# Rework of the column-exponential path and re-timing of the mask, cast and tail steps in the GAT kernel's prologue

A Trainium2 kernel in raw Bass, reviewed for correctness before it was run.

## The reference

~~~python
import numpy as np
import jax
import jax.numpy as jnp
def _softmax(x, axis=-1):
    return jax.nn.softmax(x, axis=axis)
def _gelu(x):
    return jax.nn.gelu(x, approximate=True)
def _silu(x):
    return jax.nn.silu(x)
def _sigmoid(x):
    return jax.nn.sigmoid(x)
def _layernorm(x, axis=-1, eps=1e-5):
    m = jnp.mean(x, axis=axis, keepdims=True)
    v = jnp.var(x, axis=axis, keepdims=True)
    return (x - m) / jnp.sqrt(v + eps)
def _scatter_add(tgt, idx, src, axis=0):
    return tgt.at[idx].add(src)
def _segment_sum(src, seg, n):
    return jax.ops.segment_sum(src, seg, n)
kernel_name = 'mk_adj_preln_d1_adj_256_5315cd'
def setup_inputs(seed: int = 0):
    np.random.seed(seed)
    _w = jnp.asarray
    def _rec_inputs():
        import jax
        import jax.numpy as jnp
        _gk = jax.random.key(seed)
        x = -0.0005207 + 1.001 * jax.random.normal(jax.random.fold_in(_gk, 1), (8192, 256), jnp.float32)
        _a = jax.random.bernoulli(jax.random.fold_in(_gk, 2), 0.00390625, (8192, 8192))
        adj = _a.astype(jnp.int32)
        return x, adj
    x, adj = _rec_inputs()
    def _L0_gnn_setup():
        import jax, jax.numpy as jnp
        import numpy as np
        N, F_IN, F_OUT = (8192, 256, 256)
        ALPHA = 0.2
        NEG = -9000000000000000.0
        key = jax.random.key(seed)
        k1, k2, k3, k4, k5 = jax.random.split(key, 5)
        h = jax.random.normal(k1, (N, F_IN), dtype=jnp.float32)
        adj = jax.random.randint(k2, (N, N), 0, 2, dtype=jnp.int32)
        W_w = jax.random.normal(k3, (F_IN, F_OUT), dtype=jnp.float32) / np.sqrt(F_IN)
        W_b = jax.random.normal(k4, (F_OUT,), dtype=jnp.float32) * 0.01
        a = jax.random.normal(k5, (2 * F_OUT, 1), dtype=jnp.float32) / np.sqrt(2 * F_OUT)
        return {'h': h, 'adj': adj, 'W_w': W_w, 'W_b': W_b, 'a': a}
    _L0_gnn_all = _L0_gnn_setup()
    _L0_gnn_in = {k: v for k, v in _L0_gnn_all.items() if k in ('W_w', 'W_b', 'a', )}
    del _L0_gnn_all
    return {
        "x": x,
        "adj": adj,
        "L0_gnn_W_w": _L0_gnn_in["W_w"],
        "L0_gnn_W_b": _L0_gnn_in["W_b"],
        "L0_gnn_a": _L0_gnn_in["a"],
    }
def reference(x, adj, L0_gnn_W_w, L0_gnn_W_b, L0_gnn_a):
    import jax
    import jax.numpy as jnp
    def _L0_gnn_ref(h, adj, W_w, W_b, a):
        import jax, jax.numpy as jnp
        import numpy as np
        N, F_IN, F_OUT = (8192, 256, 256)
        ALPHA = 0.2
        NEG = -9000000000000000.0
        Wh = h @ W_w + W_b
        a1 = a[:F_OUT, 0]
        a2 = a[F_OUT:, 0]
        e = jax.nn.leaky_relu((Wh @ a1)[:, None] + (Wh @ a2)[None, :], negative_slope=ALPHA)
        attention = jnp.where(adj > 0, e, NEG)
        attention = jax.nn.softmax(attention, axis=1)
        h_prime = attention @ Wh
        return h_prime
    h = jnp.maximum(_layernorm(x, axis=-1), 0.0)
    x = x + _L0_gnn_ref(h, adj, L0_gnn_W_w, L0_gnn_W_b, L0_gnn_a)
    return x
_drawn_inputs = setup_inputs
def setup_inputs(seed=0):
    import zlib
    import numpy as np
    out = dict(_drawn_inputs(seed))
    spreads = {}
    factors = {'L0_gnn_W_b': 6.633}
    for name, (base, spread) in spreads.items():
        noise = np.random.default_rng([zlib.crc32(name.encode()), seed]).standard_normal(out[name].shape)
        drawn = base * np.exp(spread * noise) if base else spread * noise
        out[name] = jnp.asarray(drawn.astype(out[name].dtype))
    for name, factor in factors.items():
        out[name] = (out[name] * factor).astype(out[name].dtype)
    return out
~~~

## The kernel before

This version passed the check below.

~~~python
import concourse.bass as bass
from concourse import mybir
from contextlib import ExitStack
F32 = mybir.dt.float32
F16 = mybir.dt.float16
BF16 = mybir.dt.bfloat16
I32 = mybir.dt.int32
ALU = mybir.AluOpType
ACT = mybir.ActivationFunctionType
AX = mybir.AxisListType
RMAX = bass.bass_isa.ReduceOp.max
RADD = bass.bass_isa.ReduceOp.add
P = 128
QP = 32
NQ = P // QP
SLOPE = 0.2
EPS = 1e-5
EXPONENT = 0x7F800000
HEADROOM = 2.0 ** 11
def walk(eng, lo, hi, cuts, body):
    edges = [lo] + [c for c in sorted(set(cuts)) if lo < c < hi] + [hi]
    for at, until in zip(edges, edges[1:]):
        yield at
        if until - at == 1:
            body(at, at)
        else:
            with eng.Fori(at, until) as pair:
                body(pair, at)
def gat_layer(nc, x, adj, W_w, W_b, a, out):
    N, F = x.shape
    F1 = F + 1
    F2 = F + 2
    SLOT = F2
    JQ = N // NQ
    NB = JQ // QP
    G = 8
    NG = NB // G
    R = 2 * P
    NSB = N // R
    NR = N // P
    SQ = NSB // NQ
    KF = F // P
    XG = 16
    SPT = 4
    AHEAD = 3
    NP = NB // 2
    NK = NB // XG
    GP = XG // 2
    LAG = GP + 3
    LOW = LAG + 1
    x_cols = x.rearrange("(a b c) f -> a c b f", a=NQ, b=NB)
    x_rows = x.rearrange("(s e m) f -> s m e f", e=2, m=P)
    out_rows = out.rearrange("(s e m) f -> s m e f", e=2, m=P)
    adj_v = adj.rearrange("(s q r) (a g j) -> s a g r q j", q=R // QP, r=QP, a=NQ, g=NG)
    srow = nc.dram_tensor("neg_s_rows", [NQ, SQ * R], F32)
    srow_by_block = srow.ap().rearrange("a (w i) -> (a w) i", w=SQ)
    ctx = ExitStack()
    with ctx:
        def sb(name, shape, dt):
            return ctx.enter_context(nc.sbuf_tensor(name, shape, dt))
        def sem(name):
            return ctx.enter_context(nc.semaphore(name))
        X = sb("X", [P, NB, 4 * SLOT], F16)
        Xp = X[:, :, :].rearrange("p b (k f) -> p b k f", k=4)
        Xw = X[:, :, :].bitcast(F32)
        x_in = Xw[:, :, 0:F]
        wh_s_t = Xw[:, :, F2:2 * F2]
        wh = Xw[:, :, F2:F2 + F]
        wh_one = Xw[:, :, F2:F2 + F1]
        s_in = Xw[:, :, F2 + F]
        t_in = Xw[:, :, F2 + F1]
        flat_hi_0 = sb("flat_hi_0", [P, AHEAD, F2], F16)
        def flat_hi(b, first=False):
            return flat_hi_0[:, b, 0:F1] if first else Xp[:, b - AHEAD, 3, 0:F1]
        nat = sb("adj_rows", [P, 2, R // QP, G * QP], I32)
        rows16 = sb("adj_rows16", [P, 2, 4, G * QP, 2], BF16)
        cols16 = sb("adj_cols16", [P, G, R], BF16)
        side = sb("side", [P, G, R], BF16)
        masks = sb("masks", [P, 4, 2, G, R], BF16)
        neg_s = sb("neg_s", [P, R], F32)
        neg_s_stage = sb("neg_s_stage", [P, R], F32)
        part = sb("part", [P, 2, 2, F1], F32)
        xres = sb("xres", [P, 2, F], F32)
        res = sb("res", [P, 2, F], F32)
        den = sb("den", [P, 4, 2], F32)
        sum_wh = sb("sum_wh", [P, F], F32)
        t_j = sb("t_j", [P, NB], F32)
        p_j = sb("p_j", [P, NB], F32)
        c_j = sb("c_j", [P, 2, NB], F32)
        uv = sb("uv", [P, 2, NR], F32)
        ext = sb("ext", [P, 1], F32)
        top = sb("top", [P, 1], F32)
        sc = sb("sc", [P, 12], F32)
        power = sb("power", [P, XG + 2], F32)
        sq = sc[:, 2:4]
        norm_w, norm_wa2 = sc[:, 2:3], sc[:, 3:4]
        wh_bound, x_bound, half_scale = sc[:, 4:5], sc[:, 6:7], sc[:, 7:8]
        reach, t_min = sc[:, 5:6], sc[:, 8:9]
        free = masks[:, :, :, :, :].rearrange("p n k b r -> p (n k b r)").bitcast(F32)
        def carve(at, *shape):
            size = 1
            for d in shape:
                size *= d
            v = free[:, at:at + size]
            if len(shape) == 2:
                v = v.rearrange("p (a b) -> p a b", a=shape[0])
            if len(shape) == 3:
                v = v.rearrange("p (a b c) -> p a b c", a=shape[0], b=shape[1])
            return v, at + size
        SLOTW = 2 * G * R // 2
        a_row, at = carve(0, 2, F)
        prod, at = carve(at, F)
        st, at = carve(at, XG, 6)
        mv, at = carve(at, XG, 2)
        rstd, at = carve(at, NB)
        shift, at = carve(at, NB)
        Wx, at = carve(at, KF, F2)
        bias, at = carve(at, F2)
        t_c, at = carve(at, NB)
        neg_sj, at = carve(at, NB)
        two_over_p, at = carve(at, NB)
        assert at <= SLOTW
        h, at = carve(SLOTW, 2, F)
        hT, at = carve(at, 2, F)
        ident, at = carve(at, P)
        wh_sum, at = carve(at, 2, F)
        ones, at = carve(at, P)
        guard, at = carve(at, 2, NR)
        s_i, at = carve(at, NR)
        quad, at = carve(at, NQ)
        assert at <= 2 * SLOTW
        diag, at = carve(2 * SLOTW, SQ * R)
        wsq, _ = carve(2 * SLOTW, KF, F2)
        srow_sb, at = carve(3 * SLOTW, SQ * R)
        assert at <= 4 * SLOTW
        acc = [[ctx.enter_context(nc.psum_tensor(f"acc{e}{k}", [P, 512], F32)) for k in range(2)]
               for e in range(2)]
        ps = [ctx.enter_context(nc.psum_tensor(f"ps{i}", [P, 512], F32)) for i in range(4)]
        ps_hT, ps_wh = ps[0:2], ps[2:4]
        s_par = sem("params_loaded")
        s_x = [sem(f"x_loaded{k}") for k in range(NB // XG)]
        s_nat = [sem(f"adj_loaded{k}") for k in range(2)]
        s_srow = sem("neg_s_rows_stored")
        s_stage = sem("neg_s_staged")
        s_xres = sem("xres_loaded")
        s_out = sem("out_stored")
        s_ident = sem("ident_step")
        s_wsq = sem("w_squares_ready")
        s_wsq_ps = sem("w_squares_in_psum")
        s_wsq_f = sem("w_squares_scaled")
        s_wnorm = sem("w_norms_ready")
        s_bound = sem("t_bound_ready")
        s_reach = sem("reach_ready")
        s_wsum_ps = sem("sum_wh_in_psum")
        s_wsum = sem("sum_wh_ready")
        s_ns0_ps = sem("first_neg_s_in_psum")
        s_ext = sem("extremes_ready")
        s_top = sem("extremes_of_all_ready")
        s_uvx = sem("row_exponents_ready")
        s_uv = sem("row_factors_ready")
        s_chain = sem("vector_chain")
        s_bn = sem("bn_step")
        s_var = sem("variance_ready")
        s_rstd = sem("rstd_ready")
        s_norm = sem("norm_factors_ready")
        s_diag = sem("diag_ready")
        s_srow_ps = sem("neg_s_rows_in_psum")
        s_scol_ps = sem("neg_s_columns_in_psum")
        s_srow_sb = sem("neg_s_rows_ready")
        s_si = sem("s_i_ready")
        s_dt = sem("t_shifted")
        s_exp = sem("column_exps_ready")
        s_c = sem("column_factors_ready")
        s_h = sem("h_ready")
        s_ht = sem("h_transposed")
        s_hT = sem("hT_ready")
        s_whp = sem("wh_in_psum")
        s_wh = sem("wh_ready")
        s_sum = sem("wh_summed")
        s_hi1 = [sem(f"steep_hi_ready{k}") for k in range(2)]
        s_hi2 = sem("flat_hi_ready")
        s_lo1 = sem("steep_lo_ready")
        s_X = sem("X_ready")
        s_relu = sem("adj_read")
        s_cast = sem("adj_cast")
        s_tr = sem("adj_transposed")
        s_side = sem("side_ready")
        s_m = sem("masks_ready")
        s_ns = sem("neg_s_ready")
        s_mul = sem("half_unit_multiplied")
        s_ev = [sem(f"acc{e}_evacuated") for e in range(2)]
        s_epi = sem("epilogue_step")
        s_res = sem("res_ready")
        EPI = 7
        block = ctx.enter_context(nc.Block())
        @block.sync
        def _(sp):
            for k in range(KF):
                sp.dma_start(Wx[:, k, 0:F], W_w[k * P:(k + 1) * P, :]).then_inc(s_par, 16)
            sp.dma_start(bias[:, 0:F], W_b.rearrange("(o f) -> o f", o=1).broadcast_to([P, F])).then_inc(s_par, 16)
            for k in range(2):
                sp.dma_start(a_row[:, k, :], a[k * F:(k + 1) * F, :].rearrange("f o -> o f").broadcast_to([P, F])).then_inc(s_par, 16)
            for k in range(NB // XG):
                for q in range(NQ):
                    sp.dma_start(x_in[QP * q:QP * (q + 1), k * XG:(k + 1) * XG, :],
                                 x_cols[q, :, k * XG:(k + 1) * XG, :]).then_inc(s_x[k], 16)
            def load_adj(sblk, g):
                for q in range(NQ):
                    sp.dma_start(nat[QP * q:QP * (q + 1), g % 2, :, :], adj_v[sblk, q, g]).then_inc(s_nat[g % 2], 16)
            def stage_neg_s(sblk):
                sp.dma_start(neg_s_stage[:, :], srow_by_block[bass.ds(sblk, 1), :].broadcast_to([P, R])).then_inc(s_stage, 16)
            def load_xres(sblk):
                sp.dma_start(xres[:, :, :], x_rows[sblk]).then_inc(s_xres, 16)
            def store(sblk):
                sp.dma_start(out_rows[sblk], res[:, :, :]).then_inc(s_out, 16)
            for g in range(NG):
                if g >= 2:
                    sp.wait_ge(s_relu, 2 * (g - 1))
                load_adj(0, g)
                if g == 1:
                    sp.wait_ge(s_srow_sb, NK)
                    sp.dma_start(srow.ap(), srow_sb[0:NQ, :]).then_inc(s_srow, 16)
                    sp.wait_ge(s_srow, 16)
                if g == 6:
                    load_xres(0)
            with sp.Fori(1, NSB) as s:
                for g in range(NG):
                    sp.wait_ge(s_relu, 2 * NG * s + 2 * (g - 1))
                    load_adj(s, g)
                    if g == 0:
                        sp.wait_ge(s_ns, s)
                        stage_neg_s(s)
                    if g == 5:
                        sp.wait_ge(s_res, s)
                        store(s - 1)
                sp.wait_ge(s_out, 16 * s)
                load_xres(s)
            sp.wait_ge(s_res, NSB)
            store(NSB - 1)
            sp.wait_ge(s_out, 16 * NSB)
        @block.gpsimd
        def _(pool):
            nc.gpsimd.memset(ident[:, :], 0.0).then_inc(s_ident, 1)
            pool.wait_ge(s_ident, 1)
            nc.gpsimd.affine_select(out=ident[:, :], in_=ident[:, :], compare_op=ALU.not_equal, fill=1.0, base=0,
                                    pattern=[[-1, P]], channel_multiplier=1).then_inc(s_ident, 1)
            nc.gpsimd.memset(power[:, 0:XG], -0.5).then_inc(s_ident, 1)
            nc.gpsimd.memset(power[:, XG:XG + 2], 0.5).then_inc(s_ident, 1)
            pool.wait_ge(s_ident, 4)
            def root(k):
                pool.wait_ge(s_var, k + 1)
                v = rstd[:, k * XG:(k + 1) * XG]
                nc.gpsimd.tensor_tensor(v, v, power[:, 0:XG], ALU.pow).then_inc(s_rstd, 1)
            root(0)
            pool.wait_ge(s_wsq_f, 1)
            nc.gpsimd.tensor_tensor(sq, sq, power[:, XG:XG + 2], ALU.pow).then_inc(s_wnorm, 1)
            for pair in range(NP + LAG):
                if pair * SPT % XG == 0 and 0 < pair * SPT // XG < NK:
                    root(pair * SPT // XG)
                if pair >= LAG:
                    b = 2 * (pair - LAG) + 1
                    pool.wait_ge(s_c, b // XG + 1)
                    nc.gpsimd.tensor_scalar(Xp[:, b, 0, 0:F1], wh_one[:, b, :], c_j[:, 0, b:b + 1], None,
                                            ALU.mult).then_inc(s_hi1[1], 1)
                if pair < NP:
                    for k in range(2):
                        b = 2 * pair + k
                        pool.wait_ge(s_wh, b + 1)
                        if pair == 0:
                            nc.gpsimd.tensor_copy(wh_sum[:, k, :], wh[:, b, :]).then_inc(s_sum, 1)
                        else:
                            pool.wait_ge(s_sum, b - 1)
                            nc.gpsimd.tensor_tensor(wh_sum[:, k, :], wh_sum[:, k, :], wh[:, b, :], ALU.add).then_inc(s_sum, 1)
                if pair == NP + 1:
                    pool.wait_ge(s_ext, 1)
                    nc.gpsimd.partition_all_reduce(top[:, :], ext[:, :], P, RMAX).then_inc(s_top, 1)
        @block.scalar
        def _(act):
            act.wait_ge(s_chain, 1 + 2 * KF)
            nc.scalar.activation(wsq, Wx, ACT.Square).then_inc(s_wsq, 1)
            act.wait_ge(s_norm, 1)
            def normalise(b, k, first):
                if not first:
                    act.wait_ge(s_ht, b - 1)
                nc.scalar.activation(h[:, k, :], x_in[:, b, :], ACT.Relu, scale=rstd[:, bass.ds(b, 1)],
                                     bias=shift[:, bass.ds(b, 1)]).then_inc(s_h, 1)
            def copy_hT(b, k, first):
                act.wait_ge(s_ht, b + 1)
                if not first:
                    act.wait_ge(s_whp, b - 1)
                nc.scalar.copy(hT[:, k, :], ps_hT[k][:, 0:F]).then_inc(s_hT, 1)
            def exps(k):
                act.wait_ge(s_dt, k + 1)
                cols = slice(k * XG, (k + 1) * XG)
                nc.scalar.activation(c_j[:, 0, cols], t_c[:, cols], ACT.Exp)
                nc.scalar.activation(c_j[:, 1, cols], t_c[:, cols], ACT.Exp, scale=SLOPE)
                nc.scalar.activation(p_j[:, cols], t_c[:, cols], ACT.Exp, scale=1.0 - SLOPE).then_inc(s_exp, 1)
            def copy_s(k):
                act.wait_ge(s_srow_ps, k + 1)
                nc.scalar.copy(srow_sb[0:NQ, 512 * k:512 * (k + 1)], acc[1][0][0:NQ, :]).then_inc(s_srow_sb, 1)
                if k == 0:
                    act.wait_ge(s_ns0_ps, 1)
                    nc.scalar.copy(neg_s[:, :], acc[1][1][:, 0:R]).then_inc(s_ns, 1)
                if k == NK - 1:
                    act.wait_ge(s_scol_ps, NK)
                    s_cols = acc[0][0][:, 0:NR].rearrange("p (w e a) -> p a w e", e=2, a=NQ)
                    for q in range(NQ):
                        nc.scalar.mul(s_i[:, q * 2 * SQ:(q + 1) * 2 * SQ].rearrange("p (w e) -> p w e", e=2),
                                      s_cols[:, q, :, :], -1.0).then_inc(s_si, 1)
            def steep_high(q):
                nc.scalar.mul(Xp[:, 2 * q, 0, 0:F1], wh_one[:, 2 * q, :],
                              c_j[:, 0, bass.ds(2 * q, 1)]).then_inc(s_hi1[0], 1)
            def flat_high(q, at):
                for k in range(2):
                    b = 2 * q + k
                    first = 2 * at + k < AHEAD
                    if not first:
                        act.wait_ge(s_X, b - AHEAD + 1)
                    nc.scalar.mul(flat_hi(b, first), wh_one[:, b, :], c_j[:, 1, bass.ds(b, 1)]).then_inc(s_hi2, 1)
            def cast(n, g, first):
                act.wait_ge(s_nat[g % 2], NQ * 8 * n + NQ * 8 * (2 - g % 2))
                if not first:
                    act.wait_ge(s_tr, n - 1)
                for e in range(2):
                    nc.scalar.activation(rows16[:, g % 2, :, :, e], nat[:, g % 2, 4 * e:4 * e + 4, :],
                                         ACT.Relu).then_inc(s_relu, 1)
                act.wait_ge(s_relu, 2 * n + 2)
                flat = rows16[:, g % 2].rearrange("p q j e -> p (q j e)")
                nc.scalar.sign(flat, flat).then_inc(s_cast, 1)
            def turn(pair, at):
                if at < NP:
                    for k in range(2):
                        if at + k < NP:
                            normalise(2 * pair + k + 1, (k + 1) % 2, at == 0 and k == 0)
                        copy_hT(2 * pair + k, k, at == 0)
                        if k == 0 and at >= LAG:
                            steep_high(pair - LAG)
                elif at >= LAG:
                    steep_high(pair - LAG)
                if at >= LAG:
                    flat_high(pair - LAG, at - LAG)
            normalise(0, 0, True)
            cuts = [1, 2, NP - 1, NP, LAG, LAG + 1, LAG + 2, LAG + 4, NP + 4, NP + 7]
            for k in range(NK):
                cuts += [k * GP - 1, (k + 1) * GP + 2, (k + 1) * GP + 3]
            for at in walk(act, 0, NP + LAG, cuts, turn):
                k, due = at // GP, at % GP
                if due == GP - 1 and k + 1 < NK:
                    act.wait_ge(s_norm, k + 2)
                if at == 2:
                    act.wait_ge(s_wnorm, 1)
                    nc.scalar.activation(reach, norm_wa2, ACT.Exp, scale=2.0 * SLOPE).then_inc(s_reach, 1)
                if due == 2 and 1 <= k:
                    exps(k - 1)
                if due == 3 and 1 <= k:
                    act.wait_ge(s_c, k)
                    copy_s(k - 1)
                if at == LAG + 4:
                    cast(0, 0, True)
                    cast(1, 1, True)
                if at == NP + 4:
                    act.wait_ge(s_wsum_ps, 1)
                    nc.scalar.copy(sum_wh[:, :], acc[0][1][:, 0:F]).then_inc(s_wsum, 1)
                    act.wait_ge(s_uvx, 1)
                    nc.scalar.activation(uv[:, :, :], uv[:, :, :], ACT.Exp).then_inc(s_uv, 1)
                    cast(2, 2, False)
                if at == NP + 7:
                    cast(3, 3, False)
            def evacuate(sblk):
                for e in range(2):
                    act.wait_ge(s_mul, 2 * NG * sblk + 2 * NG - 1 + e)
                    for k in range(2):
                        nc.scalar.mul(part[:, e, k, :], acc[e][k][:, 0:F1],
                                      uv[:, k, bass.ds(2 * sblk + e, 1)]).then_inc(s_ev[e], 1)
            for g in range(4, NG):
                cast(g, g, False)
            with act.Fori(1, NSB) as s:
                for g in range(NG):
                    cast(NG * s + g, g, False)
                    if g == 1:
                        evacuate(s - 1)
            evacuate(NSB - 1)
        @block.vector
        def _(dve):
            steps = [0]
            def step(ins):
                steps[0] += 1
                ins.then_inc(s_chain, 1)
                dve.wait_ge(s_chain, steps[0])
            step(nc.vector.memset(ones, 1.0))
            dve.wait_ge(s_par, 16 * (KF + 3))
            for k in range(KF):
                for n in range(2):
                    step(nc.vector.tensor_tensor_reduce(out=prod[:, :], in0=Wx[:, k, 0:F], in1=a_row[:, n, :],
                                                        scale=1.0, scalar=0.0, op0=ALU.mult, op1=ALU.add,
                                                        accum_out=Wx[:, k, F + n:F + n + 1]))
            def stats(b, n):
                nc.vector.bn_stats(st[:, n, :], x_in[:, b, :]).then_inc(s_bn, 1)
            def variance(k):
                cols = slice(k * XG, (k + 1) * XG)
                dve.wait_ge(s_bn, (k + 1) * XG)
                for n in range(XG):
                    ins = nc.vector.bn_aggr(mv[:, n, :], st[:, n, :])
                step(ins)
                nc.vector.tensor_scalar(rstd[:, cols], mv[:, :, 1], EPS, None, ALU.add).then_inc(s_var, 1)
            def norm(k):
                cols = slice(k * XG, (k + 1) * XG)
                dve.wait_ge(s_rstd, k + 1)
                ins = nc.vector.scalar_tensor_tensor(out=shift[:, cols], in0=mv[:, :, 0], scalar=-1.0, in1=rstd[:, cols],
                                                     op0=ALU.mult, op1=ALU.mult)
                ins.then_inc(s_norm, 1)
                dve.wait_ge(s_norm, k + 1)
            def add_bias(b, k):
                dve.wait_ge(s_whp, b + 1)
                nc.vector.tensor_tensor(wh_s_t[:, b, :], ps_wh[k][:, 0:F2], bias[:, :], ALU.add).then_inc(s_wh, 1)
            dg = diag.rearrange("p (w q r e) -> p w q r e", w=SQ, q=4, e=2)
            ns = neg_sj.rearrange("p (w e q) -> p w q e", w=SQ, e=2)
            def shift_t(k):
                cols = slice(k * XG, (k + 1) * XG)
                dve.wait_ge(s_wh, (k + 1) * XG)
                step(nc.vector.tensor_copy(t_j[:, cols], t_in[:, cols]))
                nc.vector.tensor_scalar(t_c[:, cols], t_j[:, cols], t_min, None, ALU.subtract).then_inc(s_dt, 1)
                step(nc.vector.tensor_scalar(neg_sj[:, cols], s_in[:, cols], -1.0, None, ALU.mult))
                step(nc.vector.memset(s_in[:, cols], 1.0))
                for w in range(k * SQ // NK, (k + 1) * SQ // NK):
                    ins = nc.vector.tensor_tensor(dg[:, w], prod[:, 0:QP].unsqueeze(1).unsqueeze(3).broadcast_to([P, 4, QP, 2]),
                                                  ns[:, w].unsqueeze(2).broadcast_to([P, 4, QP, 2]), ALU.mult)
                ins.then_inc(s_diag, 1)
            def column_factors(k):
                cols = slice(k * XG, (k + 1) * XG)
                p, ip = p_j[:, cols], two_over_p[:, cols]
                dve.wait_ge(s_exp, k + 1)
                step(nc.vector.tensor_scalar(p, p, 1.0, None, ALU.max))
                step(nc.vector.tensor_scalar(p.bitcast(I32), p.bitcast(I32), EXPONENT, None, ALU.bitwise_and))
                step(nc.vector.tensor_scalar(ip.bitcast(I32), p.bitcast(I32), EXPONENT, None, ALU.bitwise_xor))
                step(nc.vector.tensor_scalar(c_j[:, 1, cols], c_j[:, 1, cols], half_scale, 2.0, ALU.mult, ALU.mult))
                nc.vector.scalar_tensor_tensor(out=c_j[:, 0, cols], in0=c_j[:, 0, cols], scalar=half_scale,
                                               in1=ip, op0=ALU.mult, op1=ALU.mult).then_inc(s_c, 1)
            def row_exponents():
                dve.wait_ge(s_top, 1)
                dve.wait_ge(s_si, NQ)
                step(nc.vector.tensor_scalar(guard[:, 0, :], s_i, top[:, 0:1], None, ALU.add))
                step(nc.vector.scalar_tensor_tensor(out=guard[:, 1, :], in0=guard[:, 0, :], scalar=SLOPE,
                                                    in1=guard[:, 0, :], op0=ALU.mult, op1=ALU.max))
                step(nc.vector.tensor_scalar(s_i, s_i, t_min, None, ALU.add))
                step(nc.vector.scalar_tensor_tensor(out=uv[:, 0, :], in0=s_i, scalar=1.0, in1=guard[:, 1, :],
                                                    op0=ALU.mult, op1=ALU.subtract))
                ins = nc.vector.scalar_tensor_tensor(out=uv[:, 1, :], in0=s_i, scalar=SLOPE, in1=guard[:, 1, :],
                                                     op0=ALU.mult, op1=ALU.subtract)
                ins.then_inc(s_uvx, 1)
                dve.wait_ge(s_uvx, 1)
            def unit_masks(n, g, first_use):
                slot = g % 4
                dve.wait_ge(s_cast, n + 1)
                dve.wait_ge(s_m, 2 * n)
                src = rows16[:, g % 2].rearrange("p q j e -> p q (j e)").bitcast(I32)
                nc.vector.transpose(cols16[:, :, :].rearrange("p b i -> p (b i)").bitcast(I32)
                                    .rearrange("p (b q r) -> p q b r", b=G, q=4),
                                    src.rearrange("p q (b c) -> p q b c", b=G)).then_inc(s_tr, 1)
                if not first_use:
                    dve.wait_ge(s_mul, 2 * n - 6)
                for b in range(G):
                    col = slice(g * G + b, g * G + b + 1)
                    ins = nc.vector.tensor_scalar(side[:, b, :], neg_s[:, :], t_j[:, col], p_j[:, col],
                                                  ALU.is_lt, ALU.mult)
                ins.then_inc(s_side, 1)
                dve.wait_ge(s_tr, n + 1)
                dve.wait_ge(s_side, n + 1)
                nc.vector.tensor_tensor(masks[:, slot, 0], side[:, :, :], cols16[:, :, :], ALU.mult).then_inc(s_m, 1)
                nc.vector.tensor_tensor(masks[:, slot, 1], cols16[:, :, :], side[:, :, :], ALU.is_gt).then_inc(s_m, 1)
            def steep_low(b):
                nc.vector.scalar_tensor_tensor(out=Xp[:, b, 1, 0:F1], in0=wh_one[:, b, :], scalar=c_j[:, 0, bass.ds(b, 1)],
                                               in1=Xp[:, b, 0, 0:F1], op0=ALU.mult, op1=ALU.subtract).then_inc(s_lo1, 1)
            def flat_low(b, first):
                dve.wait_ge(s_hi2, b + 1)
                dve.wait_ge(s_lo1, b + 1)
                nc.vector.scalar_tensor_tensor(out=Xp[:, b, 2, 0:F1], in0=wh_one[:, b, :], scalar=c_j[:, 1, bass.ds(b, 1)],
                                               in1=flat_hi(b, first), op0=ALU.mult, op1=ALU.subtract).then_inc(s_X, 1)
            def finish(sblk):
                base = EPI * sblk
                for e in range(2):
                    dve.wait_ge(s_ev[e], 2 * sblk + 4)
                total = part[:, :, 0, :]
                nc.vector.tensor_tensor(total, part[:, :, 0, :], part[:, :, 1, :], ALU.add).then_inc(s_epi, 1)
                dve.wait_ge(s_epi, base + 1)
                nc.vector.tensor_scalar(den[:, 0, :], part[:, :, 0, F], 0.0, None, ALU.is_equal).then_inc(s_epi, 1)
                dve.wait_ge(s_epi, base + 2)
                nc.vector.scalar_tensor_tensor(out=den[:, 1, :], in0=den[:, 0, :], scalar=float(N), in1=part[:, :, 0, F],
                                               op0=ALU.mult, op1=ALU.add).then_inc(s_epi, 1)
                dve.wait_ge(s_epi, base + 3)
                nc.vector.reciprocal(den[:, 2, :], den[:, 1, :]).then_inc(s_epi, 1)
                dve.wait_ge(s_epi, base + 4)
                nc.vector.tensor_tensor(den[:, 3, :], den[:, 0, :], den[:, 2, :], ALU.mult).then_inc(s_epi, 1)
                dve.wait_ge(s_xres, 16 * sblk + 16)
                for e in range(2):
                    ins = nc.vector.scalar_tensor_tensor(out=res[:, e, :], in0=part[:, e, 0, 0:F], scalar=den[:, 2, e:e + 1],
                                                         in1=xres[:, e, :], op0=ALU.mult, op1=ALU.add)
                ins.then_inc(s_epi, 1)
                dve.wait_ge(s_epi, base + 6)
                for e in range(2):
                    ins = nc.vector.scalar_tensor_tensor(out=res[:, e, :], in0=sum_wh[:, :], scalar=den[:, 3, e:e + 1],
                                                         in1=res[:, e, :], op0=ALU.mult, op1=ALU.add)
                    ins.then_inc(s_epi if e == 0 else s_res, 1)
            def spread_neg_s(sblk):
                dve.wait_ge(s_stage, 16 * sblk)
                nc.vector.tensor_copy(neg_s[:, :], neg_s_stage[:, :]).then_inc(s_ns, 1)
                dve.wait_ge(s_ns, sblk + 1)
            def turn(pair, at):
                if at >= LOW:
                    q = pair - LOW
                    for n in range(2):
                        dve.wait_ge(s_hi1[n], q + 1)
                        steep_low(2 * q + n)
                    for n in range(2):
                        flat_low(2 * q + n, 2 * (at - LOW) + n < AHEAD)
                if at < NP:
                    for n in range(2):
                        add_bias(2 * pair + n, n)
                if at < (NK - 1) * XG // SPT:
                    for n in range(SPT):
                        stats(SPT * pair + XG + n, SPT * pair - at // (XG // SPT) * XG + n)
            dve.wait_ge(s_x[0], 16 * NQ)
            for n in range(XG):
                stats(n, n)
            variance(0)
            for n in range(2):
                step(nc.vector.tensor_tensor_reduce(out=prod[:, :], in0=bias[:, 0:F], in1=a_row[:, n, :],
                                                    scale=1.0, scalar=0.0, op0=ALU.mult, op1=ALU.add,
                                                    accum_out=bias[:, F + n:F + n + 1]))
            step(nc.vector.tensor_reduce(wh_bound, bias[:, 0:F], AX.X, ALU.max, apply_absolute_value=True))
            step(nc.vector.memset(quad[:, :], 0.0))
            for q in range(NQ):
                step(nc.vector.memset(quad[QP * q:QP * (q + 1), q:q + 1], 1.0))
            dve.wait_ge(s_ident, 2)
            for q in range(NQ):
                step(nc.vector.tensor_copy(prod[QP * q:QP * (q + 1), 0:QP],
                                           ident[QP * q:QP * (q + 1), QP * q:QP * (q + 1)]))
            norm(0)
            dve.wait_ge(s_wsq_ps, 1)
            step(nc.vector.tensor_reduce(sq[:, 0:1], acc[1][1][:, 0:F], AX.X, ALU.max))
            step(nc.vector.tensor_copy(sq[:, 1:2], acc[1][1][:, F + 1:F2]))
            nc.vector.tensor_scalar(sq, sq, float(F), None, ALU.mult).then_inc(s_wsq_f, 1)
            def bounds():
                dve.wait_ge(s_wnorm, 1)
                step(nc.vector.tensor_scalar(wh_bound, wh_bound, norm_w, 1.0, ALU.add, ALU.max))
                step(nc.vector.tensor_scalar(t_min, bias[:, F + 1:F2], norm_wa2, None, ALU.subtract))
            def scale():
                dve.wait_ge(s_reach, 1)
                step(nc.vector.tensor_scalar(x_bound, reach, wh_bound, None, ALU.mult))
                step(nc.vector.tensor_scalar(half_scale.bitcast(I32), x_bound.bitcast(I32), EXPONENT, EXPONENT,
                                             ALU.bitwise_and, ALU.bitwise_xor))
                step(nc.vector.tensor_scalar(half_scale, half_scale, HEADROOM, None, ALU.mult))
            cuts = [1, 3, NP, NP + 4, NP + 7, LOW, LOW + 1, LOW + 2]
            for k in range(NK):
                cuts += [k * XG // SPT, k * XG // SPT + 1, (k + 1) * GP, (k + 1) * GP + 2]
            for at in walk(dve, 0, NP + LOW, cuts, turn):
                k, due = at // GP, at % GP
                if at % (XG // SPT) == 0 and at // (XG // SPT) < NK:
                    group = at // (XG // SPT)
                    if group:
                        variance(group)
                    if group + 1 < NK:
                        dve.wait_ge(s_x[group + 1], 16 * NQ)
                if at % (XG // SPT) == 1 and 0 < at // (XG // SPT) < NK:
                    norm(at // (XG // SPT))
                if at == 1:
                    bounds()
                if at == 3:
                    scale()
                if due == 0 and k >= 1:
                    shift_t(k - 1)
                if due == 2 and k >= 1:
                    column_factors(k - 1)
                if at == NP:
                    nc.vector.tensor_reduce(ext[:, 0:1], t_j[:, :], AX.X, ALU.max).then_inc(s_ext, 1)
                if at == NP + 2:
                    dve.wait_ge(s_diag, NK)
                    dve.wait_ge(s_c, NK)
                    dve.wait_ge(s_ns, 1)
                    unit_masks(0, 0, True)
                if at == NP + 4:
                    row_exponents()
                    dve.wait_ge(s_wsum_ps, 1)
                    unit_masks(1, 1, True)
                if at == NP + 7:
                    unit_masks(2, 2, True)
            dve.wait_ge(s_srow, 16)
            unit_masks(3, 3, True)
            for g in range(4, NG):
                unit_masks(g, g, False)
            with dve.Fori(1, NSB) as s:
                spread_neg_s(s)
                for g in range(NG):
                    unit_masks(NG * s + g, g, False)
                    if g == 2:
                        finish(s - 1)
            finish(NSB - 1)
        @block.tensor
        def _(pe):
            pe.wait_ge(s_ident, 2)
            def transpose_h(b, k, first):
                pe.wait_ge(s_h, b + 1)
                if not first:
                    pe.wait_ge(s_hT, b - 1)
                for c in range(KF):
                    ins = nc.tensor.transpose(ps_hT[k][:, c * P:(c + 1) * P], h[:, k, c * P:(c + 1) * P], ident[:, :])
                ins.then_inc(s_ht, 1)
            def project(b, k, first):
                pe.wait_ge(s_hT, b + 1)
                if not first:
                    pe.wait_ge(s_wh, b - 1)
                for c in range(KF):
                    ins = nc.tensor.matmul(ps_wh[k][:, 0:F2], hT[:, k, c * P:(c + 1) * P], Wx[:, c, :],
                                           start=(c == 0), stop=(c == KF - 1))
                ins.then_inc(s_whp, 1)
            dg = diag.rearrange("p (w i e) -> p w e i", w=SQ, e=2)
            def spread_s(k):
                pe.wait_ge(s_diag, k + 1)
                if k >= 1:
                    pe.wait_ge(s_srow_sb, k)
                nc.tensor.matmul(acc[1][0][0:NQ, :], quad, diag[:, 512 * k:512 * (k + 1)],
                                 start=True, stop=True).then_inc(s_srow_ps, 1)
                if k == 0:
                    nc.tensor.matmul(acc[1][1][:, 0:R], ones[0:QP, :], diag[0:QP, 0:R],
                                     start=True, stop=True).then_inc(s_ns0_ps, 1)
                for w in range(k * SQ // NK, (k + 1) * SQ // NK):
                    for e in range(2):
                        at = (2 * w + e) * NQ
                        ins = nc.tensor.matmul(acc[0][0][:, at:at + NQ], dg[:, w, e, :], quad, start=True, stop=True)
                ins.then_inc(s_scol_ps, 1)
            def turn(pair, at):
                for k in range(2):
                    if at + k < NP:
                        transpose_h(2 * pair + k + 1, (k + 1) % 2, at == 0 and k == 0)
                    project(2 * pair + k, k, at == 0)
            pe.wait_ge(s_wsq, 1)
            for c in range(KF):
                ins = nc.tensor.matmul(acc[1][1][:, 0:F2], ones, wsq[:, c, :], start=(c == 0), stop=(c == KF - 1))
            ins.then_inc(s_wsq_ps, 1)
            transpose_h(0, 0, True)
            cuts = [1, NP - 1] + [(k + 1) * GP + 1 for k in range(NK)]
            for at in walk(pe, 0, NP, cuts, turn):
                if at % GP == 1 and at > GP:
                    spread_s(at // GP - 1)
            spread_s(NK - 1)
            pe.wait_ge(s_sum, NB)
            for k in range(2):
                ins = nc.tensor.matmul(acc[0][1][:, 0:F], ones[:, :], wh_sum[:, k, :], start=(k == 0), stop=(k == 1))
            ins.then_inc(s_wsum_ps, 1)
            pe.wait_ge(s_si, NQ)
            pe.wait_ge(s_wsum, 1)
            pe.wait_ge(s_srow_sb, NK)
            for e in range(2):
                pe.sem_inc(s_ev[e], 2)
            with pe.Fori(1, NSB + 1) as s:
                for g in range(NG):
                    pe.wait_ge(s_m, 2 * (NG * s + g + 1 - NG))
                    pe.wait_ge(s_X, G * (g + 1))
                    for e in range(2):
                        if g == 0:
                            pe.wait_ge(s_ev[e], 2 * s)
                        for b in range(G):
                            for k in range(2):
                                lhsT = masks[:, g % 4, k, b, :].rearrange("p (i e) -> p e i", e=2)[:, e, :]
                                c = g * G + b
                                parts = [Xp[:, c, 0, 0:F1], Xp[:, c, 1, 0:F1]] if k == 0 else \
                                    [flat_hi(c, c < AHEAD), Xp[:, c, 2, 0:F1]]
                                for n, rhs in enumerate(parts):
                                    ins = nc.tensor.matmul(acc[e][k][:, 0:F1], lhsT, rhs, start=(c == 0 and n == 0),
                                                           stop=(c == NB - 1 and n == 1))
                        ins.then_inc(s_mul, 1)
_INS = ["x", "adj", "L0_gnn_W_w", "L0_gnn_W_b", "L0_gnn_a"]
def kernel(**inputs):
    import numpy as np
    import concourse.bacc as bacc
    from concourse.bass_utils import run_bass_kernel_spmd
    nc = bacc.Bacc("TRN2", target_bir_lowering=False, num_devices=1)
    arrays, args = {}, []
    for name in _INS:
        arr = np.ascontiguousarray(inputs[name])
        arrays[f"in_{name}"] = arr
        args.append(nc.dram_tensor(f"in_{name}", arr.shape, mybir.dt.from_np(arr.dtype), kind="ExternalInput").ap())
    out = nc.dram_tensor("out", arrays["in_x"].shape, F32, kind="ExternalOutput").ap()
    gat_layer(nc, *args, out)
    r = run_bass_kernel_spmd(nc, [arrays], core_ids=[0])
    return r.results[0]["out"]
~~~

## The change

The shifted copy `t_c` is dropped. ScalarE forms the three column exponentials directly from `t_j`, with the shift folded into a per-partition bias `origin[n] = -SCALES[n] * t_min`. `two_over_p` gets its own buffer, so the last column factors need nothing in mask slot 0. The first mask build can then start one turn earlier on VectorE, before the last column factors, and the ScalarE casts, the `s` copies and the `sum_wh` copy are spread over the tail turns so that the engines wait less on each other.

~~~diff
--- before.py
+++ after.py
@@ -90,13 +90,16 @@
         uv = sb("uv", [P, 2, NR], F32)
         ext = sb("ext", [P, 1], F32)
         top = sb("top", [P, 1], F32)
         sc = sb("sc", [P, 12], F32)
+        two_over_p = sb("two_over_p", [P, NB], F32)
         power = sb("power", [P, XG + 2], F32)
         sq = sc[:, 2:4]
         norm_w, norm_wa2 = sc[:, 2:3], sc[:, 3:4]
         wh_bound, x_bound, half_scale = sc[:, 4:5], sc[:, 6:7], sc[:, 7:8]
         reach, t_min = sc[:, 5:6], sc[:, 8:9]
+        SCALES = [1.0, SLOPE, 1.0 - SLOPE]
+        origin = [sc[:, 9 + n:10 + n] for n in range(3)]
         free = masks[:, :, :, :, :].rearrange("p n k b r -> p (n k b r)").bitcast(F32)
         def carve(at, *shape):
             size = 1
             for d in shape:
@@ -115,11 +118,9 @@
         rstd, at = carve(at, NB)
         shift, at = carve(at, NB)
         Wx, at = carve(at, KF, F2)
         bias, at = carve(at, F2)
-        t_c, at = carve(at, NB)
         neg_sj, at = carve(at, NB)
-        two_over_p, at = carve(at, NB)
         assert at <= SLOTW
         h, at = carve(SLOTW, 2, F)
         hT, at = carve(at, 2, F)
         ident, at = carve(at, P)
@@ -167,9 +168,9 @@
         s_srow_ps = sem("neg_s_rows_in_psum")
         s_scol_ps = sem("neg_s_columns_in_psum")
         s_srow_sb = sem("neg_s_rows_ready")
         s_si = sem("s_i_ready")
-        s_dt = sem("t_shifted")
+        s_t = sem("t_ready")
         s_exp = sem("column_exps_ready")
         s_c = sem("column_factors_ready")
         s_h = sem("h_ready")
         s_ht = sem("h_transposed")
@@ -289,13 +290,13 @@
                 if not first:
                     act.wait_ge(s_whp, b - 1)
                 nc.scalar.copy(hT[:, k, :], ps_hT[k][:, 0:F]).then_inc(s_hT, 1)
             def exps(k):
-                act.wait_ge(s_dt, k + 1)
+                act.wait_ge(s_t, k + 1)
                 cols = slice(k * XG, (k + 1) * XG)
-                nc.scalar.activation(c_j[:, 0, cols], t_c[:, cols], ACT.Exp)
-                nc.scalar.activation(c_j[:, 1, cols], t_c[:, cols], ACT.Exp, scale=SLOPE)
-                nc.scalar.activation(p_j[:, cols], t_c[:, cols], ACT.Exp, scale=1.0 - SLOPE).then_inc(s_exp, 1)
+                for n, to in enumerate([c_j[:, 0, cols], c_j[:, 1, cols], p_j[:, cols]]):
+                    ins = nc.scalar.activation(to, t_j[:, cols], ACT.Exp, scale=SCALES[n], bias=origin[n])
+                ins.then_inc(s_exp, 1)
             def copy_s(k):
                 act.wait_ge(s_srow_ps, k + 1)
                 nc.scalar.copy(srow_sb[0:NQ, 512 * k:512 * (k + 1)], acc[1][0][0:NQ, :]).then_inc(s_srow_sb, 1)
                 if k == 0:
@@ -339,9 +340,9 @@
                     steep_high(pair - LAG)
                 if at >= LAG:
                     flat_high(pair - LAG, at - LAG)
             normalise(0, 0, True)
-            cuts = [1, 2, NP - 1, NP, LAG, LAG + 1, LAG + 2, LAG + 4, NP + 4, NP + 7]
+            cuts = [1, 2, NP - 1, NP, LAG, LAG + 1, LAG + 2, NP + 1, NP + 2, NP + 3, NP + 5, NP + 6, NP + 8]
             for k in range(NK):
                 cuts += [k * GP - 1, (k + 1) * GP + 2, (k + 1) * GP + 3]
             for at in walk(act, 0, NP + LAG, cuts, turn):
                 k, due = at // GP, at % GP
@@ -353,19 +354,23 @@
                 if due == 2 and 1 <= k:
                     exps(k - 1)
                 if due == 3 and 1 <= k:
                     act.wait_ge(s_c, k)
+                if (due == 3 and 1 <= k < NK) or at == NP + 1:
                     copy_s(k - 1)
-                if at == LAG + 4:
+                if at == NP:
                     cast(0, 0, True)
-                    cast(1, 1, True)
-                if at == NP + 4:
+                if at == NP + 1:
                     act.wait_ge(s_wsum_ps, 1)
                     nc.scalar.copy(sum_wh[:, :], acc[0][1][:, 0:F]).then_inc(s_wsum, 1)
+                if at == NP + 3:
+                    cast(1, 1, True)
+                if at == NP + 5:
+                    cast(2, 2, False)
+                if at == NP + 6:
                     act.wait_ge(s_uvx, 1)
                     nc.scalar.activation(uv[:, :, :], uv[:, :, :], ACT.Exp).then_inc(s_uv, 1)
-                    cast(2, 2, False)
-                if at == NP + 7:
+                if at == NP + 8:
                     cast(3, 3, False)
             def evacuate(sblk):
                 for e in range(2):
                     act.wait_ge(s_mul, 2 * NG * sblk + 2 * NG - 1 + e)
@@ -414,13 +419,12 @@
                 dve.wait_ge(s_whp, b + 1)
                 nc.vector.tensor_tensor(wh_s_t[:, b, :], ps_wh[k][:, 0:F2], bias[:, :], ALU.add).then_inc(s_wh, 1)
             dg = diag.rearrange("p (w q r e) -> p w q r e", w=SQ, q=4, e=2)
             ns = neg_sj.rearrange("p (w e q) -> p w q e", w=SQ, e=2)
-            def shift_t(k):
+            def take_s_t(k):
                 cols = slice(k * XG, (k + 1) * XG)
                 dve.wait_ge(s_wh, (k + 1) * XG)
-                step(nc.vector.tensor_copy(t_j[:, cols], t_in[:, cols]))
-                nc.vector.tensor_scalar(t_c[:, cols], t_j[:, cols], t_min, None, ALU.subtract).then_inc(s_dt, 1)
+                nc.vector.tensor_copy(t_j[:, cols], t_in[:, cols]).then_inc(s_t, 1)
                 step(nc.vector.tensor_scalar(neg_sj[:, cols], s_in[:, cols], -1.0, None, ALU.mult))
                 step(nc.vector.memset(s_in[:, cols], 1.0))
                 for w in range(k * SQ // NK, (k + 1) * SQ // NK):
                     ins = nc.vector.tensor_tensor(dg[:, w], prod[:, 0:QP].unsqueeze(1).unsqueeze(3).broadcast_to([P, 4, QP, 2]),
@@ -543,15 +547,17 @@
             def bounds():
                 dve.wait_ge(s_wnorm, 1)
                 step(nc.vector.tensor_scalar(wh_bound, wh_bound, norm_w, 1.0, ALU.add, ALU.max))
                 step(nc.vector.tensor_scalar(t_min, bias[:, F + 1:F2], norm_wa2, None, ALU.subtract))
+                for n in range(3):
+                    step(nc.vector.tensor_scalar(origin[n], t_min, -SCALES[n], None, ALU.mult))
             def scale():
                 dve.wait_ge(s_reach, 1)
                 step(nc.vector.tensor_scalar(x_bound, reach, wh_bound, None, ALU.mult))
                 step(nc.vector.tensor_scalar(half_scale.bitcast(I32), x_bound.bitcast(I32), EXPONENT, EXPONENT,
                                              ALU.bitwise_and, ALU.bitwise_xor))
                 step(nc.vector.tensor_scalar(half_scale, half_scale, HEADROOM, None, ALU.mult))
-            cuts = [1, 3, NP, NP + 4, NP + 7, LOW, LOW + 1, LOW + 2]
+            cuts = [1, 3, NP, NP + 1, NP + 4, NP + 7, LOW, LOW + 1, LOW + 2]
             for k in range(NK):
                 cuts += [k * XG // SPT, k * XG // SPT + 1, (k + 1) * GP, (k + 1) * GP + 2]
             for at in walk(dve, 0, NP + LOW, cuts, turn):
                 k, due = at // GP, at % GP
@@ -567,16 +573,15 @@
                     bounds()
                 if at == 3:
                     scale()
                 if due == 0 and k >= 1:
-                    shift_t(k - 1)
+                    take_s_t(k - 1)
                 if due == 2 and k >= 1:
                     column_factors(k - 1)
                 if at == NP:
                     nc.vector.tensor_reduce(ext[:, 0:1], t_j[:, :], AX.X, ALU.max).then_inc(s_ext, 1)
-                if at == NP + 2:
+                if at == NP + 1:
                     dve.wait_ge(s_diag, NK)
-                    dve.wait_ge(s_c, NK)
                     dve.wait_ge(s_ns, 1)
                     unit_masks(0, 0, True)
                 if at == NP + 4:
                     row_exponents()
~~~

## The check

The check is the build for the chip, then a run in the instruction-level simulator with its race detector on. The run must end, and the outputs must be finite and agree with the reference within bounds. The ways it can end:

A. it passes
B. a data race: two accesses to the same memory (SBUF, PSUM or DRAM) that nothing orders, a PSUM bank conflict among them
C. a semaphore race: a wait that different increments can meet, or an increment or clear that is not ordered with a wait and can change what the wait sees
D. deadlock or hang: instructions wait on each other for ever, whether the build finds the cycle, the simulator stops, or the run times out
E. NaN or inf turns up in an output or on the way
F. wrong values: finite, but they differ from the reference by more than the check allows
G. a read of memory that was never written or still holds another tile's data, or an access out of bounds
H. the build refuses the kernel: no space, an operand or instruction that the hardware rules do not allow, or a check of the builder such as low-precision accumulation
I. the chip stops the program with an error

## The review, before the run

Constants: NB=64, NP=32, NK=4, GP=8, LAG=11, LOW=12, NG=8, SLOTW=2048 words.

**Mask slot 0 overwritten earlier (highest risk).** `unit_masks(0, 0, True)` now runs on VectorE at turn 33, before `column_factors(3)` at 34. The scratch carved in slot 0 must be dead by then.
- `rstd` and `shift` are last read by `normalise(63)` in ScalarE turn 31. `cast(0)` follows at 32, and VectorE waits `s_cast` >= 1.
- `Wx` is last read by `project(63)`. `add_bias(63)` waited `s_whp` >= 64 in VectorE turn 31.
- `bias`, `prod` and `neg_sj` are last used by `add_bias(63)` and by `take_s_t(3)` at 32. `dve.wait_ge(s_diag, NK)` covers them.
- `column_factors(3)` touches `p_j`, `c_j`, `half_scale` and `two_over_p`, all outside the slots now. `exps(3)` reads `t_j` and `sc`. Closed.

**Dropped `s_c` wait on VectorE.**
- Mask 0 reads `p_j` columns 0..7, which `column_factors(0)` finished with stepped writes at turn 10. Columns 48..63 are first needed by `unit_masks(6)`, well after turn 34.
- `steep_low(48)` reads `c_j[:, 0]`, whose last write only increments `s_c`. It waits `s_hi1[0]` >= 25, from a `steep_high(24)` that ScalarE issues after `act.wait_ge(s_c, 4)` at 35. That wait remains although `copy_s(3)` moved away. Odd blocks go through GPSIMD's own `s_c` wait.

**`t_j` copy without a step.** It increments `s_t`, and VectorE itself never waits on that. The later stepped `neg_sj` and memset complete after it, so the `ext` reduction is ordered. `variance` already relies on the same in-order completion for `mv`. `exps(k)` waits `s_t` >= k+1, and the `origin` writes were stepped in `bounds()` at turn 1.

**Deadlock.**
- ScalarE turn p needs VectorE turn p through `s_X`. VectorE turn p needs ScalarE turn p-1.
- VectorE 33 needs `cast(0)` at ScalarE 32.
- ScalarE 33 needs PE's `spread_s(3)` and the `wh` sum. These need VectorE 32 and GPSIMD pair 31, neither of which needs ScalarE 33.
- VectorE 34 needs `exps(3)` at ScalarE 34, and ScalarE 35 needs `s_c` = 4 from VectorE 34.
- VectorE 36 needs `s_si`, `s_top` and `cast(1)` (ScalarE 35). ScalarE 38 needs `s_uvx` from VectorE 36.
- `cast(2)` at 37 needs `s_tr` >= 1 (VectorE 33) and `s_nat[0]` >= 128. SP reaches that load after `s_srow_sb` = 4 (ScalarE 33) and `s_relu` >= 2.
- `cast(3)` at 40 needs `s_tr` >= 2 (VectorE 36) and a load gated on `s_relu` >= 4. No cycle.

**Cuts.** ScalarE has edges at 32, 33, 34, 35, 37, 38 and 40. VectorE has 32, 33, 34, 36 and 39. Every `at ==` test has its edge. `copy_s` runs for 0..2 at 11, 19 and 27, and for 3 at 33: once each.

**Other slots.** Slot 1 is overwritten after `row_exponents` and `s_wsum_ps`. Slot 2 follows at 39, after PE's last `diag` read. Slot 3 still waits on `s_srow`.

**PSUM.** `acc[0][1]` is read after `s_wsum_ps`, and PE's main loop waits `s_wsum`. `acc[0][0]` and `acc[1][0]` stay guarded by `s_scol_ps`/`s_si` and `s_srow_ps`/`s_srow_sb`.

**`uv`.** The Exp is followed by `cast(3)`, whose own `s_relu` wait orders it before `evacuate`.

**Numerics.** exp(scale·t − scale·t_min) equals the old form up to rounding. The Trainium skill's page "ScalarE: Activation LUTs" gives scale and bias as one fused multiply-add, with a per-partition bias allowed. `is_lt` still compares the same `t_j`.

**Columns and space.** `origin` uses `sc` columns 9..11 of 12, previously unused. The place that deserves the least trust is space. The tensors come to about 212,156 bytes per partition before and 212,412 after, and the skill's "SBUF — State Buffer" page leaves about 208 KiB (212,992). With 32-byte rounding it is near 212,550, which fits, though little is left for padding and constants.

Chances: A 87%, B 4%, C 1%, D 2%, E 1%, F 1%, G 1%, H 3%, I 0%.

Forecast: A

## The result

The version passed the check.

## Why

The pass needs at least four things: nothing live remains in mask slot 0 when VectorE writes it at turn 33, no wait forms a cycle, every action lands on a loop edge, and the tensors fit.

**Mask slot 0.** `unit_masks(0, 0, True)` now runs one turn before `column_factors(3)`. The two slot-0 buffers still needed after turn 33 are gone from it: `two_over_p` has its own tensor, and `t_c` no longer exists.
- The other scratch is finished. `add_bias(63)` waits `s_whp` >= 64, which follows `project(63)`, the copy of `hT`, the transpose and `normalise(63)` in turn. That closes `Wx`, `rstd` and `shift`.
- `take_s_t(3)` waits `s_wh` >= 64, which closes `bias`. `dve.wait_ge(s_diag, NK)` closes `prod` and `neg_sj`.
- Had `two_over_p` stayed at words 1926 to 1989 of the slot, `column_factors(3)` would have written over part of block 7 of `masks[:, 0, 1]`.

**Waits on `s_c`.** In VectorE code order, the mask at 33 stands before the fourth `s_c` increment at 34. Keeping `dve.wait_ge(s_c, NK)` there would have made VectorE wait for itself.
- ScalarE's `act.wait_ge(s_c, k)` stays at turn 35 while `copy_s(3)` moves to 33. Had the wait moved along, ScalarE at 33 would have waited for `column_factors(3)`. That step waits for `exps(3)`, which ScalarE issues only at 34.
- The wait that remains still protects `c_j`: `steep_high(24)` follows it, and VectorE's `steep_low(48)` waits `s_hi1[0]` >= 25.

**Other waits.** In the tail turns, the loop body of ScalarE turn p needs that of VectorE turn p through `s_X`, and the body of VectorE turn p needs that of ScalarE turn p-1.
- `cast(0)` at ScalarE 32 serves the mask at 33. `cast(1)` at 35 serves the mask at VectorE 36.
- `cast(2)` at 37 needs a load that SP issues after `s_srow_sb` reaches 4, at ScalarE 33.
- The Exp on `uv` at 38 needs `s_uvx` from VectorE 36.

**Edges.** `walk` yields only at the start of its range and at listed cuts inside it, and VectorE gained `NP + 1`. Without it, turns 32 and 33 would form one loop and mask 0 would be skipped. `unit_masks(1)` would then wait for `s_m` >= 2 with nothing having incremented it.

**The bias.** `origin` takes `sc` columns 9 to 11, which nothing else names. `bounds()` steps those writes at turn 1, and ScalarE first reads them at turn 10, after `s_t`. The value `scale*t - scale*t_min` is the old exponent up to rounding.

**Space.** The tensors grow by 256 bytes to 212,412 per partition, against about 208 KiB. The build accepted this.

The slips above were not run. The printed result does not give the margin on the bounds, the allocator's padding or any gain in time.

## On a chip

The result shown is from a simulator only, so a run on a chip is still open, as are real engine timing and any gain from the earlier mask. ScalarE's Exp is a piecewise cubic, measured at up to 165 ULP on inputs in [1,2) by the Trainium skill's page "ScalarE: Activation LUTs", and nothing shown says how closely the simulator follows that.

## The review in hindsight

The forecast was right. The step that decided it was treating mask slot 0 as the main risk and naming, for the carved buffers used late in the prologue, the last use and what orders it before the mask write. The review then asked what the removed `s_c` wait had also been protecting. It found the replacement in `steep_high(24)`, ordered after "`act.wait_ge(s_c, 4)` at 35".

The turn-by-turn dependency list for ScalarE and VectorE was also needed, because several steps changed their relative order and one misplaced wait would have closed a cycle.

For `rstd` and `shift` the review leaned on `cast(0)` following `normalise(63)` on ScalarE. The chain through `s_whp`, which it used for `Wx`, closes them without relying on completion order within one engine. This does not change the verdict.

Space was a reasonable place to trust least, since by its count only a few hundred bytes were left before rounding, and the build settled it.

## What to carry to other kernels

When a step that overwrites shared scratch moves earlier, list every buffer carved from that memory with its last reader, and find the wait that now stands between them. When a wait is removed or left behind, check both whether its increment now comes later in the same engine's code and what else it was protecting. In a loop split at listed edges, check that every turn test has its edge on that engine, since a missing one can skip the action silently.
